# A change to a kernel

A Trainium2 kernel in raw Bass. Each change is traced through the code before it is run; then its result is given, and at the end why.

## The inputs

From the reference program:

~~~python
kernel_name = 'mk_adj_resnorm_d2_adj_r2_282e44'
~~~

The reference program's inputs, by name, type and shape:

~~~text
x: float32 [8, 1024, 128]
adj: float32 [1024, 1024]
L0_gnn_W1: float32 [128, 256]
L0_gnn_W2: float32 [256, 512]
L0_gnn_W3: float32 [512, 128]
L1_gnn_Wg0: float32 [128, 128]
L1_gnn_bg0: float32 [128]
L1_gnn_Wg1: float32 [128, 128]
L1_gnn_bg1: float32 [128]
L1_gnn_Wih: float32 [4, 512, 128]
L1_gnn_Whh: float32 [4, 512, 128]
L1_gnn_bih: float32 [4, 512]
L1_gnn_bhh: float32 [4, 512]
~~~

## The kernel

This version passes the check below. Parts that the changes do not touch are left out, as marked.

~~~python
from collections import namedtuple
from contextlib import ExitStack
import numpy as np
import concourse.bass as bass
import concourse.mybir as mybir
F32 = mybir.dt.float32
F32R = mybir.dt.float32r
I32 = mybir.dt.int32
ALU = mybir.AluOpType
ACT = mybir.ActivationFunctionType
P = 128
BANK = 512
BANKS = 8
HI, LO = 0, 1
EPS = 1e-5
LN_STEPS = 2 + 2 + 4 + 3
SKIPS = 4
GI, GF, GG, GO = range(4)
BLOCKS, RUNS = 4, 12
RUN, PITCH = 86, 88
PER_BLOCK = RUNS // BLOCKS
OPEN_BLOCK = PER_BLOCK * RUN
def node_order(n):
    return np.arange(n).reshape(n // BLOCKS, BLOCKS).T.reshape(n)
def build(nc, x, adj_t, w1, w2, w3, wg0, bg0, wg1, bg1, wih_t, whh_t, bih, bhh, out):
    B, N, F = x.shape[0], P * x.shape[2], x.shape[3]
    H1, H2 = w1.shape[1], w2.shape[1]
    MT = N // P
    HALVES = N // BANK
    K2, K3 = H1 // P, H2 // P
    PAIRS = B // 2
# ... lines 32 to 34 left out
    with ctx:
        base = (nc.sbuf_base + 63) // 64 * 64
        top = [base]
        def place(nbytes):
            at = top[0]
            top[0] += (nbytes + 63) // 64 * 64
            return at
        def sb(name, shape, dt, at=None):
            size = 4 * int(np.prod(shape[1:]))
            return nc.alloc_sbuf_tensor_at(name, shape, dt, offset=place(size) if at is None else at)
        KB = 1024
# ... lines 46 to 49 left out
        xb = sb("xb", [P, B, MT, F], F32, xb_at)
# ... lines 51 to 76 left out
        WIDE, NARROW = BANK + 2, 4 * RUN
        lstm_end = [r3_at]
        def lstm(name, shape, dt):
            at = lstm_end[0]
            lstm_end[0] += (4 * int(np.prod(shape[1:])) + 63) // 64 * 64
            return sb(name, shape, dt, at)
# ... lines 83 to 99 left out
        OUT_BEFORE_LATE = 4
# ... lines 101 to 113 left out
        NORMS = 3 * MT
        stats = sb("stats", [P, NORMS, 6], F32)
        mv = sb("mv", [P, NORMS, 2], F32)
        took_wait = sb("took_wait", [P, 2], F32)
        newton = sb("newton", [P, 3, NORMS], F32)
        assert top[0] <= nc.sbuf_usable_end
        ps = ctx.enter_context(nc.psum_tensor("ps", [P, BANKS, BANK], F32))
        def sem(name):
            return ctx.enter_context(nc.semaphore(name))
# ... lines 123 to 132 left out
        ln_step = sem("ln_step")
# ... lines 134 to 140 left out
        acc_step = sem("acc_step")
        acc_hi, acc_lo = sem("acc_hi"), sem("acc_lo")
        sum_mm, sum_hi, sum_lo = sem("sum_mm"), sem("sum_hi"), sem("sum_lo")
        bias_mm, bias_set = sem("bias_mm"), sem("bias_set")
        bias_add = sem("bias_add")
        lw_hi, lw_lo = sem("lw_hi"), sem("lw_lo")
        gate_mm = sem("gate_mm")
        gate_act = sem("gate_act")
        cell_done = sem("cell_done")
        tanh_done = sem("tanh_done")
        h_done = sem("h_done")
        runs_set = sem("runs_set")
        fin_mm = sem("fin_mm")
        fin_add = sem("fin_add")
        shift_set = sem("shift_set")
        out_ready = sem("out_ready")
        open_set = sem("open_set")
        out_early, out_done = sem("out_early"), sem("out_done")
        out_part = [sem("out_part0"), sem("out_part1"), sem("out_part2")]
        rows_done = [sem("rows_done0"), sem("rows_done1")]
        A1, P1, A2, P2, P3, A3 = HALVES, MT * H1 // BANK, HALVES * K2, HALVES * K3, 2 * HALVES, MT // 2
        A_MM = A1 + P1 + A2 + P2 + P3
        A_LO = A_MM + 1
        A_MM_PAIR, A_LO_PAIR = 2 * A_MM + A3, 2 * A_LO + A3
        A_HI = A_LO - HALVES
        A_HI_PAIR = 2 * A_HI
        PRE = ["adj0 left", "x0 first", "adj0 right", "x1 first", "x0 rest", "adj1 left", "adj1 right",
               "adj2 left", "adj2 right", "x1 rest", "adj3 left", "adj3 right", "adj4", "adj5", "adj6", "w1", "adj7",
               "w2 w3"]
        X_FIRST, HALVED = 2, 4
        A_PRE = len(PRE) - 1
        def prepared(name):
            return PRE.index(name) + 1
        H2_UNIT, S3_UNIT, TURNED = 0, 1, 2
        TAIL_UNITS = ([(H2_UNIT, 0, g) for g in range(K3)] + [(H2_UNIT, 1, 0), (H2_UNIT, 1, 1), (S3_UNIT, 0, 0), (H2_UNIT, 1, 2), (H2_UNIT, 1, 3),
                      (TURNED, 0, 0), (S3_UNIT, 1, 0), (TURNED, 1, 0)])
        assert K3 == 4 and len(TAIL_UNITS) == P2 + P3
        def tail_unit(j, *unit):
            return j * A_MM + A1 + P1 + A2 + TAIL_UNITS.index(unit)
        assert A_MM_PAIR % BANKS == 0
        def a_lo_of(q):
            if q < 0:
                return a_lo_of(q + A_MM_PAIR) - A_LO_PAIR
            if q >= 2 * A_MM:
                return 2 * A_LO + (q - 2 * A_MM) + 1
            j, r = divmod(q, A_MM)
            return j * A_LO + r + 1 + (r >= A1 + P1 + A2)
        def a_lo_of_first(q):
            if q < 0:
                return 0
            if q >= A_MM + A1:
                return a_lo_of(q)
            return q - A_MM + A1 + 2 if q >= A_MM else q + 2 + (A1 if q >= A1 else 0)
        LW = 2 * SKIPS - 1
        B_PRE = MT
        ADDED = 7
        B_MM = 8
        GB = 6
        def splits(slot):
            return slot < B - 1
        def units_of(slot):
            return [item[:2] for item in items(slot) if not isinstance(item, Step)
                    and (item[0] in ("wg0", "wg1") or item[0] in ("adj_x", "adj_h") and item[3] == MT)]
        def unit_at(slot, name, i):
            return units_of(slot).index((name, i))
        def bank_of(slot, name, half):
            if slot > 0:
                return GB + half
            return (4 if name == "adj_h" else 2) + half
        def b_lo_of(slot, name, i):
            before_it = units_of(slot)[:unit_at(slot, name, i)]
            return len(before_it) + 1 + (splits(slot) and ("adj_h", 1) in before_it)
        def split_at(slot):
            return b_lo_of(slot, "adj_h", 1) + 1
        Step = namedtuple("Step", "stream p s w0 n back held")
        WINDOWS = {1: BANK, 2: N // 2, 3: 4 * RUN, 4: 3 * RUN}
        X, Y, Z = 0, 1, 2
        def step(stream, p, s, w0=0, back=None, held=False):
            return Step(stream, p, s, w0, WINDOWS[p], (2 if stream == X else 1) if back is None else back, held)
        def finished_by(item, begun):
            begun.append(item)
            last = len(begun) - item.held
            ended, begun[:] = begun[:last], begun[last:]
            return ended
        FIRST = [("adj_x", 0, 0, 6), ("rowsum",), ("adj_x", 0, 6, 8), ("adj_x", 1, 0, 5), ("bias",), ("wg0", 0), ("adj_x", 1, 5, 8), ("adj_h", 0, 0, 2),
                 ("wg0", 1), ("adj_h", 0, 2, 4), ("adj_h", 1, 0, 4), ("weights",), ("adj_h", 0, 4, 8), ("adj_h", 1, 4, 8), ("split",), ("wg1", 0), ("wg1", 1)]
        SECOND = [("pair_stats",), ("adj_x", 0, 0, 8), ("adj_x", 1, 0, 4), step(Y, 1, 0), ("adj_x", 1, 4, 8), ("wg0", 0), ("wg0", 1),
                  step(Y, 1, 0, BANK), ("pair_root",), ("adj_h", 0, 0, 8), step(Y, 2, 0), ("adj_h", 1, 0, 8), ("split",), ("wg1", 0),
                  step(Y, 2, 1), ("wg1", 1)]
        SLOT = [step(Y, 1, 0), ("stats", 0, 8, 3), ("adj_x", 0, 0, 8), ("ahead",), step(X, 3, 0),
# ... lines 231 to 236 left out
        THIRD = [("adj_x", 0, 0, 8), step(Y, 1, 0), ("ahead",), step(X, 3, 0),
# ... lines 238 to 240 left out
                step(X, 4, 2), ("adj_h", 1, 6, 8), ("split",), ("wg1", 0), ("ahead",),
                step(X, 4, 3, held=True), ("ahead",), step(Y, 2, 0), ("wg1", 1), ("pair_scale",),
                ("ahead",), ("fin", 0, 4, 2), step(Y, 2, 1), ("fin", 4, 8, 2)]
        DRAIN = [("ahead",), ("stats", 0, 8, 3), ("adj_x", 0, 0, 8), step(Y, 1, 0), ("adj_x", 1, 0, 7),
                step(X, 3, 0), ("wg0", 0), ("adj_x", 1, 7, 8), step(X, 3, 1), step(Y, 1, 0, BANK, held=True),
                ("wg0", 1), ("root", 0, 8, 3), step(X, 3, 2), ("scale", 0, 8, 3), ("adj_h", 0, 0, 7),
                ("adj_h", 1, 0, 8), ("adj_h", 0, 7, 8), ("ahead",), step(X, 4, 0), ("wg1", 1), ("wg1", 0),
                step(Y, 2, 0)]
        LAST = [step(Z, 1, 0), step(Y, 2, 1, back=2), step(X, 4, 1, back=3, held=True),
                step(Z, 1, 0, BANK, held=True), step(Y, 3, 0, back=2, held=True), ("fin", 0, 4, 3),
                step(X, 4, 2, back=3, held=True), step(Z, 2, 0, held=True), step(Y, 3, 1, back=2),
                ("stats", 0, 2, 3), step(Z, 2, 1), step(Y, 3, 2, back=2, held=True), step(Z, 3, 0),
                ("stats", 2, 3, 3), step(X, 4, 3, back=3, held=True), step(Y, 4, 0, back=2), step(Z, 3, 1),
                step(Y, 4, 1, back=2), step(Z, 3, 2), ("ahead",), ("fin", 4, 8, 3),
                step(Y, 4, 2, back=2, held=True), step(Z, 4, 0), ("fin", 0, 4, 2), ("ahead",),
                step(Y, 4, 3, back=2, held=True), ("stats", 3, 8, 3), step(Z, 4, 1), ("busy", 6), ("fin", 4, 8, 2),
                ("stats", 0, 8, 2), step(Z, 4, 2), ("root2", 0, 8, 2), ("ahead",), ("busy", 7), step(Z, 4, 3), ("shift", 0, 8, 3),
                ("shift", 0, 8, 2), ("fin", 0, 4, 1), ("fin", 4, 8, 1), ("stats", 0, 8, 1), ("root", 0, 8, 1),
                ("shift", 6, 8, 1), ("scale", 0, 6, 1)]
        SLOTS = B + 1
        OPEN_TILES = (BLOCKS - 1) * MT // BLOCKS
        LAST_PARTS = [item[1:3] for item in LAST if not isinstance(item, Step) and item[0] in ("scale", "shift")
                      and item[3] == 1]
        BY_PARTS = B - 1 - len(rows_done)
        def rows_ready(slot, t0, t1, back):
            e = slot - back
            if e == B - 1:
                return out_part[LAST_PARTS.index((t0, t1))]
            return rows_done[e - BY_PARTS] if e >= BY_PARTS else out_ready
        def parts_of(e):
            return sum(not isinstance(item, Step) and item[0] in ("scale", "shift") and slot - item[3] == e
                       for slot, full in ((B - 1, DRAIN), (B, LAST)) for item in full)
        TWO_ROOTS = B - 2
        NORM_COLUMN = {B - 3: MT, B - 2: 0, B - 1: 2 * MT}
        def norm_column(e):
            return NORM_COLUMN.get(e, 0)
        def items(slot):
            if slot == SLOTS - 1:
                return LAST
            full = DRAIN if slot == B - 1 else (FIRST, SECOND, THIRD)[slot] if slot < 3 else SLOT
            kept = []
            for i, item in enumerate(full):
                if item == ("ahead",):
                    back = next(u for u in full[i:] if isinstance(u, Step)).back
                elif item[0] in ("rowsum", "bias", "weights", "pair_stats", "pair_root", "pair_scale"):
                    back = 0
                elif isinstance(item, Step):
                    back = item.back
                else:
                    back = item[-1] if item[0] in ("fin", "stats", "root", "root2", "scale", "shift") else 0
                if slot < back:
                    continue
                if isinstance(item, Step) and slot == 1:
                    item = item._replace(held=False)
                kept.append(item)
            return kept
        def gates_of(s):
            return (GI, GG, GO) if s == 0 else (GI, GG, GF, GO)
        def steps_of(slot):
            return [item for item in items(slot) if isinstance(item, Step)]
        def count(slot, name):
            return sum(item[0] == name for item in items(slot) if not isinstance(item, Step))
        def ends(u):
            return u.p == SKIPS and u.s == SKIPS - 1
        def cell_steps(u):
            return (2 if u.s > 0 else 0) + (0 if ends(u) else 2)
        def high_counts(slot):
            n, begun, counts = 0, [], []
            for u in steps_of(slot):
                n += 2 if u.s > 0 else 0
                for v in finished_by(u, begun):
                    n += 0 if ends(v) else 2
                    counts.append(n)
            return counts
        PER_SLOT = {
# ... lines 316 to 324 left out
        AHEAD = {k: [sum(f(m) for m in range(n)) for n in range(SLOTS + 1)] for k, f in PER_SLOT.items()}
        LOOP0 = 3
        TURNS = (B - 1 - LOOP0) // 2
        PER_TURN = {k: v[LOOP0 + 2] - v[LOOP0] for k, v in AHEAD.items()}
        assert PER_TURN["gate"] % GB == 0
        def ahead(what, slot, turn, more=0):
            n = AHEAD[what][slot] + more
            return n if turn is None else turn * PER_TURN[what] + n
        def batch_of(slot, turn, back):
            n = slot - back
            return n if turn is None else turn * 2 + n
        def slots(eng, body):
            for slot in range(LOOP0):
                body(slot, None)
            with eng.Fori(0, TURNS) as turn:
                for slot in (LOOP0, LOOP0 + 1):
                    body(slot, turn)
            for slot in range(LOOP0 + 2 * TURNS, SLOTS):
                body(slot, None)
        def before(slot, k, same):
            back, at = 0, k
            while True:
                own_steps = steps_of(slot - back)
                for i in range(at - 1, -1, -1):
                    if same(own_steps[i], back):
                        return sum(len(steps_of(slot - b)) for b in range(1, back + 1)) + k - i
                back += 1
                if slot - back < 1:
                    return None
                at = len(steps_of(slot - back))
        def needs(slot, k):
            u = steps_of(slot)[k]
            if u.s > 0:
                return before(slot, k, lambda v, b: b + v.back == u.back
                              and (v.p, v.s, v.w0) == (u.p, u.s - 1, u.w0))
            if u.p == 1:
                return None
            return before(slot, k, lambda v, b: b + v.back == u.back and (v.p, v.s) == (u.p - 1, u.p - 2))
        def high_count(slot, k):
            first = slot
            while k < 0:
                first -= 1
                k += len(steps_of(first))
            return AHEAD["cell"][first] - AHEAD["cell"][slot] + high_counts(first)[k]
        def span(u):
            return slice(0, u.n)
        def h_in(slot, back):
            return ht_last if slot - back == B - 1 else ht
        def runs_in(slot, back):
            return hw_last if slot - back == B - 1 else hw_late if slot - back == B - 2 else hw
        def full_in(slot, back):
            return hfull_last if slot - back == B - 1 else hfull_late if slot - back == B - 2 else hfull
        def rows_kept(slot, back):
            return slot - back >= B - 2
        def rows_by_node(u, slot):
            full = full_in(slot, u.back)[:]
            if u.p == 1:
                b = u.w0 * BLOCKS // N
                return full.rearrange("q (b u) -> q b u", b=BLOCKS)[:, b:b + 2, 0:N // BLOCKS]
            return full.rearrange("q (w s u) -> q s w u", w=2, s=2)[:, 1, :, 0:N // BLOCKS]
        def gates_in(stream):
            return (gates_x, gates, gates_last)[stream]
        def hstep_in(stream):
            return (hstep_x, hstep, hstep_last)[stream]
        def place_before(slot, k):
            u = steps_of(slot)[k]
            return before(slot, k, lambda v, b: v.stream == u.stream and span(v).start < span(u).stop
                          and span(u).start < span(v).stop)
        def inputs_of(u, slot, i):
            if u.p == 1:
                return h0[:, i, u.w0:u.w0 + u.n]
            if u.p == 2:
                return h_in(slot, u.back)[:, i, :].rearrange("q (w s u) -> q s w u", w=2, s=2)[:, u.s]
            return runs_in(slot, u.back)[:, i, :].rearrange("q (w s v) -> q s w v", s=u.p, v=PITCH)[:, u.s, :, 0:RUN]
        def spread(of, first, rows):
            return bass.AP(tensor=of, offset=first, ap=[[int(np.prod(of.shape[1:])), P], *rows,
                                                        [1, PER_BLOCK], [PER_BLOCK, RUN]])
        def half_of_runs(part, odd):
            return part.rearrange("q (a b s v) -> q s b a v", a=PER_BLOCK, s=2, v=PITCH)[:, odd, :, :, 0:RUN]
        def loop_slot_steps_match():
            for slot in (LOOP0, LOOP0 + 1):
                for k in range(len(steps_of(slot))):
                    assert needs(slot, k) == needs(slot + 2, k)
                    if needs(slot, k) is not None:
                        assert high_count(slot, k - needs(slot, k)) == high_count(slot + 2, k - needs(slot, k))
        loop_slot_steps_match()
        def whh(p):
            return SKIPS + p - 2
        def f32(ap):
            return ap.bitcast(F32)
        block = ctx.enter_context(nc.Block())
        @block.sync
        def _(sp):
            def load_x(j):
                sp.dma_start(xb[:, j], x[j]).then_inc(x_in[j], 16)
            for m in range(MT):
                sp.dma_start(square[:, m, :], adj_t[m * P:(m + 1) * P, :]).then_inc(adj_in[m], 16)
                if m == 0:
                    load_x(0)
                    load_x(1)
                if m == 4:
                    sp.dma_start(w0_raw[:, 0:H1], w1).then_inc(w1_in, 16)
            sp.dma_start(w0_raw[:, H1:H1 + K2 * H2].rearrange("p (k g) -> p k g", k=K2),
                         w2.rearrange("(k p) g -> p k g", p=P)).then_inc(w0_in, 16)
            sp.dma_start(w0_raw[:, H1 + K2 * H2:].rearrange("p (k g) -> p k g", k=K3),
                         w3.rearrange("(k p) g -> p k g", p=P)).then_inc(w0_in, 16)
            for b in range(2, B):
                sp.dma_start(xb[:, b], x[b]).then_inc(xr_in, 16)
            for k, small in enumerate((wg0, wg1, bg0, bg1)):
                sp.dma_start(wg_raw[:, k, :], small).then_inc(lw_in, 16)
            sp.dma_start(lb_raw[:, 0, :], bih).then_inc(lw_in, 16)
            sp.dma_start(lb_raw[:, 1, :], bhh).then_inc(lw_in, 16)
            sp.dma_start(lw_raw[:, 0:SKIPS, :], wih_t.rearrange("s f g -> f s g")).then_inc(lw_in, 16)
            sp.dma_start(lw_raw[:, SKIPS:, :], whh_t[1:].rearrange("s f g -> f s g")).then_inc(lw_in, 16)
            sp.wait_ge(a_mm, PAIRS * A_MM_PAIR - A3)
            for m in range(MT):
                sp.dma_start(adj_raw[:, m, :], adj_t[m * P:(m + 1) * P, :]).then_inc(adj_in[m], 16)
            with sp.Fori(0, OUT_BEFORE_LATE) as b:
                sp.wait_ge(out_ready, b + 2)
                sp.dma_start(out[bass.ds(b, 1)].rearrange("b p t c -> p (b t) c"),
                             xb[:, bass.ds(b, 1)].rearrange("p b t c -> p (b t) c")).then_inc(out_early, 16)
            for b in range(OUT_BEFORE_LATE, B - 1):
                if b < BY_PARTS:
                    sp.wait_ge(out_ready, b + 2)
                else:
                    sp.wait_ge(rows_done[b - BY_PARTS], parts_of(b))
                sp.dma_start(out[b], xb[:, b]).then_inc(out_done, 16)
            for v, (t0, t1) in enumerate(LAST_PARTS):
                sp.wait_ge(out_part[v], 1)
                sp.dma_start(out[B - 1][:, t0:t1, :],
                             xb[:, B - 1, t0:t1, :]).then_inc(out_done, 16)
            sp.wait_ge(out_early, 16 * OUT_BEFORE_LATE)
            sp.wait_ge(out_done, 16 * (B - 1 + len(LAST_PARTS) - OUT_BEFORE_LATE))
        @block.gpsimd
        def _(pool):
            nc.gpsimd.memset(ident_f[:], 1.0).then_inc(eye_set, 1)
            pool.wait_ge(eye_set, 1)
            nc.gpsimd.affine_select(out=ident_f[:], in_=ident_f[:], compare_op=ALU.is_equal, fill=0.0,
                                    base=0, pattern=[[-1, P]], channel_multiplier=1).then_inc(eye_set, 1)
            back = 1
            for slot in range(back, SLOTS):
                steps = steps_of(slot)
                ready = max(k for k, u in enumerate(steps) if u.p == 1 and u.back == back)
                if slot - back < B - 2:
                    ready = max([ready] + [k for k, u in enumerate(steps) if (u.p, u.s) == (4, 2)])
                if slot - back == B - 2:
                    pool.wait_ge(out_early, 16 * OUT_BEFORE_LATE)
                pool.wait_ge(h_done, AHEAD["unit"][slot] + ready + 1)
                of, to = h_in(slot, back), runs_in(slot, back)
                for i in (HI, LO):
                    last = nc.gpsimd.tensor_copy(half_of_runs(to[:, i, :], 0), f32(spread(of, i * N, [[N // 2, 2]])))
                last.then_inc(runs_set, 1)
        @block.tensor
        def _(pe):
            def product(dst, stat, mov, start, stop):
                pe.matmul(dst, stat(HI), mov(HI), start=start, stop=False)
                pe.matmul(dst, stat(HI), mov(LO), start=False, stop=False)
                return pe.matmul(dst, stat(LO), mov(HI), start=False, stop=stop)
            def adj_by(dst, src, half, m0=0, m1=MT, tile_ready=None):
                for m in range(m0, m1):
                    if tile_ready is not None:
                        tile_ready(m)
                    last = product(dst, lambda i: src(i, m),
                                   lambda i: adj[:, i, m, half * BANK:(half + 1) * BANK], m == 0, m == MT - 1)
                return last
            def pair_products(it, first=False):
                waited = [-A_PRE]
                lo_of = a_lo_of_first if first else a_lo_of
                def lo_reached(n):
                    if n > waited[0]:
                        waited[0] = n
                        pe.wait_ge(a_lo, it * A_LO_PAIR + (A_PRE + n))
                def bank_free(q):
                    if first and q < A_MM and q % BANKS in (A_MM % BANKS, A_MM % BANKS + 1):
                        lo_reached(lo_of(A_MM + q % BANKS - A_MM % BANKS))
                    elif first and A_MM <= q - BANKS < A_MM + A1:
                        lo_reached(lo_of(q - 2 * BANKS))
                    else:
                        lo_reached(lo_of(q - BANKS))
                def turn_half(j, half):
                    q = tail_unit(j, TURNED, half, 0)
                    bank_free(q)
                    lo_reached(lo_of(tail_unit(j, S3_UNIT, half, 0)))
                    for t in range(4):
                        nt = (4 * half + t) * P
                        last = pe.transpose(ps[:, q % BANKS, t * F:(t + 1) * F], s3t[:, nt:nt + P], ident_f[:])
                    last.then_inc(a_mm, 1)
                for j in range(2):
# ... lines 513 to 515 left out
                    if first:
                        def hi_by_now(name):
                            pe.wait_ge(a_hi, prepared(name))
                        def lo_by_now(name):
                            lo_reached(prepared(name) - A_PRE)
                        X0, X1 = (node, 0), (node_b, A_MM)
                        def term(elem, m, half, a, b):
                            of, q0 = elem
                            pe.matmul(ps[:, (q0 + half) % BANKS, :], of[:, a, m * P:(m + 1) * P],
                                      adj[:, b, m, half * BANK:(half + 1) * BANK],
                                      start=(m == 0 and (a, b) == (HI, HI)), stop=False)
                        def by_half(elem, m, half):
                            of, q0 = elem
                            product(ps[:, (q0 + half) % BANKS, :], lambda i: of[:, i, m * P:(m + 1) * P],
                                    lambda i: adj[:, i, m, half * BANK:(half + 1) * BANK],
                                    False, True).then_inc(a_mm, 1)
                        for m in range(MT) if j == 0 else ():
                            names = ([f"adj{m} left", f"adj{m} right"] if m < HALVED else [f"adj{m}"] * HALVES)
# ... lines 534 to 592 left out
                            def x_tile(i, m):
                                return node[:, i, m * P:(m + 1) * P]
# ... lines 595 to 619 left out
                            def h1_ready(m):
                                lo_reached(lo_of(h1_unit + m // per))
# ... lines 622 to 663 left out
            IDLE = (3, 2)
            def idle_products(n):
                for _ in range(n):
                    pe.matmul(ps[:, BANKS - 3, :], s3[:, HI, 0, 0, :],
                              s3[:, HI, 0:2].rearrange("p t j c -> p (t j c)"), start=True, stop=True)
# ... lines 669 to 674 left out
            def bias_product(dst, stat, mov, start):
                return pe.matmul(dst, stat, mov, start=start, stop=True)
            def pe_slot(slot, turn):
                waited = [-B_MM - 1]
                def lo_reached(n):
                    if n > waited[0]:
                        waited[0] = n
                        pe.wait_ge(b_lo, ahead("lo", slot, turn, B_PRE + n))
                def bank_free(name, i):
                    mine = units_of(slot)
                    held = [u for u in mine[:unit_at(slot, name, i)] if bank_of(slot, *u) == bank_of(slot, name, i)]
                    if held:
                        lo_reached(b_lo_of(slot, *held[-1]))
                    elif slot == 2:
                        lo_reached(b_lo_of(1, "wg1", i) - PER_SLOT["lo"](1))
                    elif slot >= 3:
                        pe.wait_ge(fin_add, ahead("fin", slot, turn, i - 1))
                def mm_unit(name, half):
                    return ps[:, bank_of(slot, name, half), :]
                if slot == 1:
                    pe.wait_ge(a_lo, A_PRE + PAIRS * A_LO_PAIR)
                def hi_reached(n):
                    pe.wait_ge(b_hi, ahead("lo", slot, turn, B_PRE + n))
                k, gate, n_fin, begun = 0, 0, 0, False
                for item in items(slot):
# ... lines 700 to 707 left out
                        def gate_bank(a):
                            return ps[:, (AHEAD["gate"][slot] + gate + a) % GB, 0:u.n]
                        def gate_bank_free(a):
                            n = gate + a + 1 - GB
                            if AHEAD["gate"][slot] + n > 0:
                                pe.wait_ge(gate_act, ahead("gate", slot, turn, n))
                        def h_ready():
                            pe.wait_ge(h_done, ahead("unit", slot, turn, k - reads + 1))
                        def high_ready():
                            pe.wait_ge(cell_step, ahead("cell", slot, turn, high_count(slot, k - reads)))
                        def gate_products(weight, state, start, stop, low_ready=None):
                            def term(a, i, j, last=False):
                                done = pe.matmul(gate_bank(a), lw[:, i, weight, names[a] * F:(names[a] + 1) * F],
                                                 state(j), start=start and (i, j) == (HI, HI), stop=stop and last)
                                if stop and last:
                                    done.then_inc(gate_mm, 1)
# ... lines 724 to 757 left out
                        def tile_split(m):
                            pe.wait_ge(b_lo, m + 1)
# ... lines 760 to 811 left out
                        def h_tile_ready(m):
                            lo_reached(b_lo_of(slot, "wg0", m // 4))
# ... lines 814 to 817 left out
                    elif item[0] == "wg1":
# ... lines 819 to 826 left out
                        pe.matmul(mm_unit("wg1", half), wgs[:, HI, 1, :], z[:, LO, cols],
                                  start=False, stop=True).then_inc(b_mm, 1)
                    elif item[0] == "busy":
                        pe.wait_ge(gate_act, ahead("gate", slot, turn, gate))
                        for _ in range(item[1]):
                            pe.matmul(ps[:, (AHEAD["gate"][slot] + gate + 4) % GB, :], wgs[:, HI, 0, :],
                                      lw[:, HI, 0, :], start=True, stop=True)
                    elif item[0] == "fin":
                        _, t0, t1, back = item
                        if t1 <= OPEN_TILES:
                            pe.wait_ge(open_set, batch_of(slot, turn, back) + 1)
                        else:
                            last_step = before(slot, k, lambda w, b: b + w.back == back and w.p == SKIPS
                                               and w.s == SKIPS - 1)
                            pe.wait_ge(h_done, ahead("unit", slot, turn, k - last_step + 1))
                        if slot < B:
                            lo_reached(b_lo_of(slot, "wg1", n_fin))
                            assert n_fin < 2
                        else:
                            lo_reached(0)
                            if n_fin > 1:
                                pe.wait_ge(fin_add, ahead("fin", slot, turn, n_fin - 1))
                        for t in range(t0, t1):
                            at = t // 2 * OPEN_BLOCK + t % 2 * P
                            last = pe.transpose(ps[:, GB + n_fin % 2, (t - t0) * F:(t - t0 + 1) * F],
                                                full_in(slot, back)[:, at:at + P], ident_f[:])
                        last.then_inc(fin_mm, 1)
                        n_fin += 1
            slots(pe, pe_slot)
        @block.scalar
        def _(act):
            def x_hi(batch, done):
                src = xb[:, batch:batch + 1] if isinstance(batch, int) else xb[:, bass.ds(batch, 1)]
                nc.scalar.activation(node[:, HI, :], src.rearrange("p b t c -> p (b t c)"),
                                     ACT.Copy).then_inc(done, 1)
            squares = [0]
            def square_here(m, cols):
                act.wait_ge(adj_in[m], 16)
                nc.scalar.activation(square[:, m, cols], square[:, m, cols], ACT.Square).then_inc(sq_act, 1)
                squares[0] += 1
                act.wait_ge(sq_act, squares[0])
            def adj_hi(m, cols):
                nc.scalar.activation(adj[:, HI, m, cols], square[:, m, cols], ACT.Copy).then_inc(a_hi, 1)
            def x_part_hi(dst, src):
                nc.scalar.activation(dst, src.rearrange("p t c -> p (t c)"), ACT.Copy).then_inc(a_hi, 1)
# ... lines 872 to 915 left out
                    def hi_part(dst, func):
                        act.wait_ge(a_mm, mm0 + (q + 1))
                        nc.scalar.activation(dst, ps[:, (j * A_MM + q) % BANKS, :], func).then_inc(a_hi, 1)
# ... lines 919 to 951 left out
            for m in range(MT):
                act.wait_ge(adj_in[m], 32)
                if m < MT - 1:
                    act.wait_ge(adj_used, (PAIRS - 1) * (MT - 1) + (m + 1))
                else:
                    act.wait_ge(a_mm, PAIRS * A_MM_PAIR)
                nc.scalar.activation(adj[:, HI, m, :], adj_raw[:, m, :], ACT.Copy).then_inc(b_hi, 1)
            act.wait_ge(acc_step, ADDED - 1)
            nc.scalar.activation(h0[:, HI, :], tile_sum[:], ACT.Copy).then_inc(acc_hi, 1)
            def act_slot(slot, turn):
                def hi_part(name, half, dst, func):
                    act.wait_ge(b_mm, ahead("mm", slot, turn, unit_at(slot, name, half) + 1))
                    nc.scalar.activation(dst, ps[:, bank_of(slot, name, half), :], func).then_inc(b_hi, 1)
                k, gate, begun, n_ended, n_shift = 0, 0, [], 0, 0
                for item in items(slot):
# ... lines 967 to 1013 left out
                    elif item[0] == "shift":
# ... lines 1015 to 1018 left out
                        for t in range(*item[1:3]):
                            rows = xb[:, b:b + 1, t, :] if isinstance(b, int) else xb[:, bass.ds(b, 1), t, :]
                            rows = rows.rearrange("p b c -> p (b c)")
                            last = nc.scalar.activation(rows, rows, ACT.Identity, bias=newton[:, 2, col + t:col + t + 1],
                                                        scale=newton[:, 1, col + t:col + t + 1])
                        last.then_inc(rows_ready(slot, *item[1:]), 1)
            slots(act, act_slot)
        @block.vector
        def _(dve):
            def lo_part(dst, src, hi, done):
                nc.vector.tensor_tensor(dst, src, f32(hi), ALU.subtract).then_inc(done, 1)
            def lo_relu(dst, src, hi, done):
                nc.vector.scalar_tensor_tensor(out=dst, in0=src, scalar=0.0, in1=f32(hi), op0=ALU.max,
                                               op1=ALU.subtract).then_inc(done, 1)
            def pick(b, n):
                return slice(b, b + n) if isinstance(b, int) else bass.ds(b, n)
            def x_lo(batch, done):
                src = xb[:, batch:batch + 1] if isinstance(batch, int) else xb[:, bass.ds(batch, 1)]
                lo_part(node[:, LO, :], src.rearrange("p b t c -> p (b t c)"), node[:, HI, :], done)
            def row_stats(groups):
                nc.vector.memset(took_wait[:, 0:1], 0.0)
                for g, rows in groups:
                    last = nc.vector.bn_stats(stats[:, g, :], rows)
                return last
            def group_stats(groups, at, free=None):
                row_stats(groups).then_inc(ln_step, 1)
                dve.wait_ge(ln_step, at + 1)
                if free is not None:
                    dve.wait_ge(*free)
                nc.vector.memset(took_wait[:, 1:2], 0.0)
                for g, _ in groups:
                    last = nc.vector.bn_aggr(mv[:, g, :], stats[:, g, :])
                last.then_inc(ln_step, 1)
# ... lines 1052 to 1078 left out
            def scale_rows(groups, at, done):
                dve.wait_ge(ln_step, at + LN_STEPS)
                for g, rows in groups:
                    last = nc.vector.tensor_scalar(rows, rows, mv[:, g, 0:1], newton[:, 1, g:g + 1],
                                                   ALU.subtract, ALU.mult)
                last.then_inc(done, 1)
            def square_part(landed, m, cols):
                dve.wait_ge(landed, 16)
                nc.vector.tensor_tensor(square[:, m, cols], square[:, m, cols], square[:, m, cols],
                                        ALU.mult).then_inc(sq_done, 1)
            def adj_lo(m, cols):
                lo_part(adj[:, LO, m, cols], square[:, m, cols], adj[:, HI, m, cols], a_lo)
            def x_part_lo(dst, src, hi):
                lo_part(dst, src.rearrange("p t c -> p (t c)"), hi, a_lo)
# ... lines 1093 to 1140 left out
                    def bank():
                        return ps[:, (j * A_MM + q) % BANKS, :]
                    def hi_ready():
                        dve.wait_ge(a_hi, hi0 + (n_hi + 1))
# ... lines 1145 to 1191 left out
            def pair_sums(it):
                for u in range(A3):
                    q = 2 * A_MM + u
                    dve.wait_ge(a_mm, it * A_MM_PAIR + (q + 1))
                    rows = xb[:, pick(it * 2, 2), 2 * u:2 * u + 2, :]
                    nc.vector.tensor_tensor(rows, rows, ps[:, q % BANKS, :].rearrange(
                        "p (t j c) -> p j t c", t=2, j=2), ALU.add).then_inc(a_lo, 1)
            def pair_rows(it):
                return [(MT * j + t, xb[:, pick(it * 2 + j, 1), t, :].rearrange("p b c -> p (b c)"))
                        for j in range(2) for t in range(MT)]
            def pair_stats(it):
                dve.wait_ge(a_lo, it * A_LO_PAIR + (A_PRE + A_LO_PAIR))
                group_stats(pair_rows(it), it * LN_STEPS)
# ... lines 1205 to 1217 left out
            nc.vector.tensor_scalar(brow[:], f32(bparts[:, HI, :, :]), sel[:, 2:3], None,
                                    ALU.mult).then_inc(own, 1)
            dve.wait_ge(own, 3)
            nc.vector.scalar_tensor_tensor(out=brow[:].rearrange("p a c -> p (a c)"),
# ... lines 1222 to 1228 left out
            for m in range(MT):
                for n in range(1 if m == 0 else m + 2, min(m + 3, ADDED)):
# ... lines 1231 to 1233 left out
                    nc.vector.tensor_tensor(tile_sum[:], adj_raw[:, 0, :] if n == 1 else tile_sum[:],
                                            adj_raw[:, n, :], ALU.add).then_inc(acc_step, 1)
                dve.wait_ge(b_hi, m + 1)
                lo_part(adj[:, LO, m, :], adj_raw[:, m, :], adj[:, HI, m, :], b_lo)
# ... lines 1238 to 1241 left out
            def dve_slot(slot, turn):
                def hi_ready(n):
                    dve.wait_ge(b_hi, ahead("lo", slot, turn, B_PRE + n))
                gate, n_cell, n_fin, n_norm, begun, n_ended = 0, 0, 0, 0, [], 0
                def in_place(u, g):
                    return gates_in(u.stream)[:, g, span(u)]
                def step_reached(n):
                    dve.wait_ge(cell_step, ahead("cell", slot, turn, n))
                for item in items(slot):
                    if isinstance(item, Step) or item == ("end",):
                        if isinstance(item, Step):
                            u = item
                            def work(g):
                                return in_place(u, g)
# ... lines 1256 to 1263 left out
                            if u.s == 0:
                                nc.vector.tensor_tensor(work(4), work(GI), work(GG), ALU.mult).then_inc(cell_done, 1)
                            else:
                                nc.vector.tensor_tensor(work(GI), work(GI), work(GG), ALU.mult).then_inc(cell_step, 1)
                                dve.wait_ge(gate_act, ahead("gate", slot, turn, gate + 3))
                                nc.vector.tensor_tensor(work(GF), work(GF), work(4), ALU.mult).then_inc(cell_step, 1)
                                n_cell += 2
                                step_reached(n_cell)
                                nc.vector.tensor_tensor(work(4), work(GI), work(GF), ALU.add).then_inc(cell_done, 1)
                            gate += len(gates_of(u.s))
                            ended = finished_by(u, begun)
# ... lines 1275 to 1277 left out
                        for v in ended:
# ... lines 1279 to 1281 left out
                            if ends(v):
                                block = full_in(slot, v.back)[:, (BLOCKS - 1) * OPEN_BLOCK:]
                                nc.vector.tensor_tensor(
                                    block.rearrange("q (v a) -> q a v", a=PER_BLOCK),
                                    h.rearrange("q (a v) -> q a v", a=PER_BLOCK),
                                    tanh.rearrange("q (a v) -> q a v", a=PER_BLOCK), ALU.mult).then_inc(h_done, 1)
                                continue
                            kept = rows_kept(slot, v.back)
                            if kept and v.p < 3 and v.s == v.p - 1:
                                h, tanh = (part.rearrange("q (b u) -> q b u", b=2) for part in (h, tanh))
                                rows = rows_by_node(v, slot)
                                nc.vector.tensor_tensor(rows, h, tanh, ALU.mult).then_inc(cell_step, 1)
                                h = rows
                            else:
                                nc.vector.tensor_tensor(h, h, tanh, ALU.mult).then_inc(cell_step, 1)
                            step_reached(n_cell + 1)
                            if v.s < v.p - 1:
# ... lines 1299 to 1317 left out
                            if kept and (v.p, v.s) == (3, 2):
                                rows = bass.AP(tensor=full_in(slot, v.back), offset=2 * OPEN_BLOCK,
                                               ap=[[BLOCKS * OPEN_BLOCK, P], [1 - OPEN_BLOCK, BLOCKS - 1],
                                                   [PER_BLOCK, RUN]])
                                nc.vector.tensor_copy(rows, h[:, 0:BLOCKS - 1]).then_inc(open_set, 1)
                            lo_part(lo, h, hi, h_done)
                            n_cell += 2
                            if (v.p, v.s) == (3, 2) and not kept:
# ... lines 1326 to 1329 left out
                                nc.vector.tensor_tensor(full_in(slot, v.back)[:].rearrange(
                                    "q (b v a) -> q b a v", b=BLOCKS, a=PER_BLOCK)[:, 0:BLOCKS - 1], hi, lo,
                                    ALU.add).then_inc(open_set, 1)
                        continue
                    if item[0] == "weights":
# ... lines 1335 to 1347 left out
                    elif item[0] == "rowsum":
# ... lines 1349 to 1351 left out
                        nc.vector.tensor_scalar(rowsum[:], f32(h0[:, HI, :]), sel[:, 0:1], None,
                                                ALU.mult).then_inc(own, 1)
                        dve.wait_ge(own, own_pre + 1)
                        nc.vector.scalar_tensor_tensor(
                            out=rowsum[:], in0=f32(h0[:, LO, :]), scalar=sel[:, 1:2], in1=f32(rowsum[:]),
                            op0=ALU.mult, op1=ALU.add).then_inc(sum_lo, 1)
                    elif item[0] == "wg0":
                        if slot == 0:
                            dve.wait_ge(bias_set, 1 + item[1])
                        dve.wait_ge(b_mm, ahead("mm", slot, turn, unit_at(slot, "wg0", item[1]) + 1))
                        unit = ps[:, bank_of(slot, *item[:2]), :]
                        nc.vector.tensor_tensor(unit, unit, bias0[item[1]][:], ALU.add).then_inc(bias_add, 1)
                        hi_ready(b_lo_of(slot, "wg0", item[1]))
                        lo_relu(node[:, LO, cols], ps[:, bank_of(slot, *item[:2]), :], node[:, HI, cols], b_lo)
                    elif item[0] == "adj_h" and item[3] == MT:
                        hi_ready(b_lo_of(slot, "adj_h", item[1]))
                        lo_part(z[:, LO, cols], ps[:, bank_of(slot, *item[:2]), :], z[:, HI, cols], b_lo)
                    elif item[0] == "split":
                        hi_ready(b_lo_of(slot, "adj_h", 1) + 1)
                        x_lo(batch_of(slot, turn, -1), b_lo)
                    elif item[0] == "wg1":
                        hi_ready(b_lo_of(slot, "wg1", item[1]))
                        lo_relu(h0[:, LO, cols], ps[:, bank_of(slot, *item[:2]), :], h0[:, HI, cols], b_lo)
                    elif item[0] == "fin":
                        _, t0, t1, back = item
                        dve.wait_ge(fin_mm, ahead("fin", slot, turn, n_fin + 1))
                        rows = xb[:, pick(batch_of(slot, turn, back), 1), t0:t1, :].rearrange(
                            "p b t c -> p (b t c)")
                        nc.vector.tensor_tensor(rows, rows, ps[:, GB + n_fin % 2, 0:(t1 - t0) * F],
                                                ALU.add).then_inc(fin_add, 1)
                        n_fin += 1
                    elif item[0] in ("stats", "root", "root2", "scale", "shift"):
                        b = batch_of(slot, turn, item[-1])
                        t0, t1 = item[1:3]
                        e = slot - item[-1]
                        col = norm_column(e)
                        groups = [(col + t, xb[:, pick(b, 1), t, :].rearrange("p b c -> p (b c)")) for t in range(t0, t1)]
                        at = PAIRS * LN_STEPS + ahead("norm", slot, turn, n_norm)
                        if item[0] == "stats":
                            dve.wait_ge(fin_add, ahead("fin", slot, turn, n_fin))
                            free = (out_ready, e if e == TWO_ROOTS else b + 1)
                            group_stats(groups, at, free if t0 == 0 and e < B - 1 else None)
                            n_norm += 2
                        elif item[0] == "root":
                            inverse_root(groups, at - 2)
                            n_norm += LN_STEPS - 2
                        elif item[0] == "root2":
                            assert e == TWO_ROOTS
                            inverse_root([(g, None) for g in range(2 * MT)], at - 2)
                            n_norm += LN_STEPS - 2
                        elif item[0] == "scale":
                            scale_rows(groups, at - LN_STEPS, rows_ready(slot, *item[1:]))
                        else:
                            dve.wait_ge(ln_step, at)
                            nc.vector.scalar_tensor_tensor(
                                out=newton[:, 2, col + t0:col + t1], in0=mv[:, col + t0:col + t1, 0], scalar=-1.0,
                                in1=newton[:, 1, col + t0:col + t1],
                                op0=ALU.mult, op1=ALU.mult).then_inc(shift_set, 1)
            slots(dve, dve_slot)
def kernel(x, adj, L0_gnn_W1, L0_gnn_W2, L0_gnn_W3, L1_gnn_Wg0, L1_gnn_bg0, L1_gnn_Wg1, L1_gnn_bg1,
           L1_gnn_Wih, L1_gnn_Whh, L1_gnn_bih, L1_gnn_bhh):
    import concourse.bacc as bacc
    from concourse.bass_utils import run_bass_kernel_spmd
    def rows(b):
        return np.broadcast_to(b, (P, b.shape[0]))
    def per_feature(b):
        return np.asarray(b).reshape(SKIPS, 4, P).transpose(2, 0, 1).reshape(P, SKIPS * 4)
# ... lines 1419 to 1429 left out
    for name, a in host.items():
        a = np.ascontiguousarray(a)
        arrays[f"in_{name}"] = a
        args.append(nc.dram_tensor(f"in_{name}", a.shape, mybir.dt.from_np(a.dtype), kind="ExternalInput").ap())
    out = nc.dram_tensor("out_0", (b, P, n // P, f), F32, kind="ExternalOutput").ap()
# ... lines 1435 to 1438 left out
~~~

## The check

Each version is built for the chip and then run in the instruction-level simulator with its race detector on. The run must end, and the outputs must be finite and agree with the reference within bounds. A version can fail by a data race, a semaphore race, a deadlock, NaN or inf, wrong values, a read of memory that it has not written, or a refusal by the build. The simulator fills memory that was never written with NaN and refuses most reads of bytes that still belong to an earlier tile. The race detector takes semaphore waits and drains, with what follows from them, as order. Queue order serves between TensorE's matmuls and transposes, except in the row-tile case below; on another engine it does not order a compute instruction's write after an earlier compute instruction's read, whatever the distance. It also counts as data races, when nothing orders them, two engines on one PSUM bank and 32-partition quadrant, reads included; two matmuls from different row tiles of one tiling mode into one bank and quadrant; and two Pool instructions in which different Q7 cores both read or both write the same 16 partitions, the cores being counted from each operand's start partition. A wait on an engine's compute instruction covers its earlier compute instructions. Most reads of SBUF or PSUM bytes last written under another tensor's name are refused, padding included.

## Change 1, to the kernel above

~~~diff
--- before.py
+++ after.py
@@ -153,6 +153,7 @@
         fin_mm = sem("fin_mm")
         fin_add = sem("fin_add")
         shift_set = sem("shift_set")
+        pool_add = sem("pool_add")
         out_ready = sem("out_ready")
         open_set = sem("open_set")
         out_early, out_done = sem("out_early"), sem("out_done")
@@ -253,10 +254,12 @@
                 ("stats", 2, 3, 3), step(X, 4, 3, back=3, held=True), step(Y, 4, 0, back=2), step(Z, 3, 1),
                 step(Y, 4, 1, back=2), step(Z, 3, 2), ("ahead",), ("fin", 4, 8, 3),
                 step(Y, 4, 2, back=2, held=True), step(Z, 4, 0), ("fin", 0, 4, 2), ("ahead",),
-                step(Y, 4, 3, back=2, held=True), ("stats", 3, 8, 3), step(Z, 4, 1), ("busy", 6), ("fin", 4, 8, 2),
-                ("stats", 0, 8, 2), step(Z, 4, 2), ("root2", 0, 8, 2), ("ahead",), ("busy", 7), step(Z, 4, 3), ("shift", 0, 8, 3),
-                ("shift", 0, 8, 2), ("fin", 0, 4, 1), ("fin", 4, 8, 1), ("stats", 0, 8, 1), ("root", 0, 8, 1),
-                ("shift", 6, 8, 1), ("scale", 0, 6, 1)]
+                step(Y, 4, 3, back=2, held=True), ("stats", 3, 8, 3), ("stats", 0, 4, 2), step(Z, 4, 1), ("ahead",),
+                ("fin", 4, 8, 2), ("stats", 4, 8, 2), step(Z, 4, 2), ("root2", 0, 8, 2), ("ahead",),
+                ("fin", 0, 4, 1), ("busy", 3), step(Z, 4, 3, held=True), ("fin", 4, 6, 1), ("stats", 0, 2, 1),
+                ("end",), ("shift", 0, 8, 2), ("shift", 0, 8, 3), ("stats", 2, 6, 1), ("fin", 6, 8, 1),
+                ("stats", 6, 8, 1), ("root", 0, 8, 1), ("shift", 5, 8, 1), ("scale", 0, 5, 1)]
+        POOL_ADDS = ()
         SLOTS = B + 1
         OPEN_TILES = (BLOCKS - 1) * MT // BLOCKS
         LAST_PARTS = [item[1:3] for item in LAST if not isinstance(item, Step) and item[0] in ("scale", "shift")
@@ -268,12 +271,18 @@
                 return out_part[LAST_PARTS.index((t0, t1))]
             return rows_done[e - BY_PARTS] if e >= BY_PARTS else out_ready
         def parts_of(e):
-            return sum(not isinstance(item, Step) and item[0] in ("scale", "shift") and slot - item[3] == e
+            return sum(not isinstance(item, Step) and item[0] in ("scale", "shift", "pool_scale") and slot - item[3] == e
                        for slot, full in ((B - 1, DRAIN), (B, LAST)) for item in full)
         TWO_ROOTS = B - 2
         NORM_COLUMN = {B - 3: MT, B - 2: 0, B - 1: 2 * MT}
         def norm_column(e):
             return NORM_COLUMN.get(e, 0)
+        def pool_adds(slot, item):
+            return slot == B and item[1:] in POOL_ADDS
+        def adds_so_far(slot, n_fin):
+            first = [item for item in items(slot) if item[0] == "fin"][:n_fin]
+            by_pool = sum(pool_adds(slot, item) for item in first)
+            return by_pool, n_fin - by_pool
         def items(slot):
             if slot == SLOTS - 1:
                 return LAST
@@ -287,7 +296,7 @@
                 elif isinstance(item, Step):
                     back = item.back
                 else:
-                    back = item[-1] if item[0] in ("fin", "stats", "root", "root2", "scale", "shift") else 0
+                    back = item[-1] if item[0] in ("fin", "stats", "root", "root2", "scale", "shift", "pool_scale") else 0
                 if slot < back:
                     continue
                 if isinstance(item, Step) and slot == 1:
@@ -474,6 +483,29 @@
                 for i in (HI, LO):
                     last = nc.gpsimd.tensor_copy(half_of_runs(to[:, i, :], 0), f32(spread(of, i * N, [[N // 2, 2]])))
                 last.then_inc(runs_set, 1)
+            n_fin, n_norm = 0, 0
+            for item in items(B):
+                if item[0] == "fin":
+                    _, t0, t1, back = item
+                    if pool_adds(B, item):
+                        pool.wait_ge(fin_mm, AHEAD["fin"][B] + n_fin + 1)
+                        rows = xb[:, B - back, t0:t1, :].rearrange("p t c -> p (t c)")
+                        nc.gpsimd.tensor_tensor(rows, rows, ps[:, GB + n_fin % 2, 0:(t1 - t0) * F],
+                                                ALU.add).then_inc(pool_add, 1)
+                    n_fin += 1
+                elif item[0] == "stats":
+                    n_norm += 2
+                elif item[0] in ("root", "root2"):
+                    n_norm += LN_STEPS - 2
+                elif item[0] == "pool_scale":
+                    _, t0, t1, back = item
+                    pool.wait_ge(ln_step, PAIRS * LN_STEPS + AHEAD["norm"][B] + n_norm)
+                    for t in range(t0, t1):
+                        g = norm_column(B - back) + t
+                        rows = xb[:, B - back, t, :]
+                        last = nc.gpsimd.tensor_scalar(rows, rows, mv[:, g, 0:1], newton[:, 1, g:g + 1],
+                                                       ALU.subtract, ALU.mult)
+                    last.then_inc(rows_ready(B, t0, t1, back), 1)
         @block.tensor
         def _(pe):
             def product(dst, stat, mov, start, stop):
@@ -844,8 +876,11 @@
                             assert n_fin < 2
                         else:
                             lo_reached(0)
-                            if n_fin > 1:
-                                pe.wait_ge(fin_add, ahead("fin", slot, turn, n_fin - 1))
+                            by_pool, by_dve = adds_so_far(slot, n_fin - 1) if n_fin > 1 else (0, 0)
+                            if by_pool:
+                                pe.wait_ge(pool_add, by_pool)
+                            if by_dve:
+                                pe.wait_ge(fin_add, ahead("fin", slot, turn, by_dve))
                         for t in range(t0, t1):
                             at = t // 2 * OPEN_BLOCK + t % 2 * P
                             last = pe.transpose(ps[:, GB + n_fin % 2, (t - t0) * F:(t - t0 + 1) * F],
@@ -1374,6 +1409,9 @@
                         lo_relu(h0[:, LO, cols], ps[:, bank_of(slot, *item[:2]), :], h0[:, HI, cols], b_lo)
                     elif item[0] == "fin":
                         _, t0, t1, back = item
+                        if pool_adds(slot, item):
+                            n_fin += 1
+                            continue
                         dve.wait_ge(fin_mm, ahead("fin", slot, turn, n_fin + 1))
                         rows = xb[:, pick(batch_of(slot, turn, back), 1), t0:t1, :].rearrange(
                             "p b t c -> p (b t c)")
@@ -1388,7 +1426,11 @@
                         groups = [(col + t, xb[:, pick(b, 1), t, :].rearrange("p b c -> p (b c)")) for t in range(t0, t1)]
                         at = PAIRS * LN_STEPS + ahead("norm", slot, turn, n_norm)
                         if item[0] == "stats":
-                            dve.wait_ge(fin_add, ahead("fin", slot, turn, n_fin))
+                            by_pool, by_dve = adds_so_far(slot, n_fin) if slot == B else (0, n_fin)
+                            if by_pool:
+                                dve.wait_ge(pool_add, by_pool)
+                            if by_dve:
+                                dve.wait_ge(fin_add, ahead("fin", slot, turn, by_dve))
                             free = (out_ready, e if e == TWO_ROOTS else b + 1)
                             group_stats(groups, at, free if t0 == 0 and e < B - 1 else None)
                             n_norm += 2
~~~

### Trace

1. The hunks in order.
 - `pool_add` is a new semaphore.
 - The tail of `LAST` is reordered. `("stats",0,8,2)` splits into (0,4) and (4,8). An `("ahead",)` is added after `step(Z,4,1)`. `("busy",6)` goes and `("busy",7)` becomes 3. `step(Z,4,3)` becomes held, with an `("end",)`. `("fin",4,8,1)` splits into (4,6) and (6,8). The batch B-1 stats split into three, and its output parts become (5,8) and (0,5). The two eight-tile shifts swap. `POOL_ADDS = ()`.
 - `parts_of` and `items` learn "pool_scale". `pool_adds` and `adds_so_far` are new.
 - Pool gets a second loop over `items(B)`.
 - PE `fin`: the wait on `fin_add` is rewritten for slot B (PSUM banks 6 and 7).
 - DVE `fin`: a skip for pool adds.
 - DVE `stats`: the wait on `fin_add` is rewritten for every slot and guarded by `if by_dve`.

2. Does Pool touch PSUM? `nc.gpsimd.tensor_tensor(rows, rows, ps[...])` would be illegal, since Pool has no PSUM access. `item[1:] in ()` is always false, so the line is never issued. `LAST` holds no "pool_scale", so `tensor_scalar` is never issued either. Steps compare `item[0]`, an int, with strings, which is harmless. The Pool loop emits nothing, and `pool_add` is neither incremented nor waited on.

3. The PE fin waits in slot B. The fins are n_fin 0..6: (0,4,3), (4,8,3), (0,4,2), (4,8,2), (0,4,1), (4,6,1), (6,8,1), in banks 6,7,6,7,6,7,6. At n_fin = 2 `adds_so_far(slot,1)` gives (0,1), so the wait is AHEAD+1 and bank 6 is free. At n_fin = 6 it gives (0,5): add 4, the last reader of bank 6, is done. These are the old values `n_fin - 1`.

4. Are the tiles ready? OPEN_TILES = 3*8//4 = 6, so (0,4,1) and (4,6,1) wait `open_set >= B`, which is met by `step(Z,3,2)`. Tile 5 reads from 2*258+128 up to 772, inside block 2. The held Z 4,3 result writes only from column 3*258 = 774. The bytes are disjoint. (6,8,1) waits `h_done` at the last step; on DVE `("end",)` comes before that fin's add, so there is no cycle on the printed lines.

5. Held step and "end". DVE prints `item == ("end",)`. The tanh on ScalarE is in the left-out part of act_slot, so its handling of "end" cannot be read. On the queue order of `LAST`, "end" precedes both shifts, so ScalarE need not wait on `shift_set` before that tanh. `high_counts` lacks an entry for Z 4,3 only; its predecessor Z 4,2 still has one, which is all that `high_count` asks for.

6. The added "ahead" after Z 4,1. `gate_bank_free(a)` needs at most gate-2 activations, two of Z 4,1's four, and these depend on nothing later in PE's queue. `("busy",3)` waits for all gates and uses bank offset +4, apart from the opened +0..+3. Closed, as far as the bank functions are printed.

7. Norm counts in slot B: stats 2,4,6,8,10; root2 19; stats 21; the shifts wait 21; stats 23, 25; root 34; `shift(5,8,1)` waits 34; the scale gets at-11 = 23 and waits 23+11 = 34. They agree. For (0,4,2), `free` is `out_ready >= B-2`, already reached in DRAIN, and (4,8,2) follows it in the same stream.

8. Output parts: LAST_PARTS = [(5,8),(0,5)], using `out_part[0]` and `[1]`, one increment each, waited as 1. `parts_of(B-3)` and `parts_of(B-2)` are both 1. The `out_done` total stays 16*(B-1+2-4). The swapped shifts signal different `rows_done` semaphores, so only timing moves.

9. The DVE stats wait in other slots. Before: `dve.wait_ge(fin_add, ahead("fin", slot, turn, n_fin))`, issued even at n_fin = 0, where it means AHEAD["fin"][slot], all adds of earlier slots. Now `by_pool, by_dve = ... (0, n_fin)`, then `if by_dve:`. With n_fin = 0 the wait is gone. Which slots have stats before any fin? `SLOT` has it second, after `step(Y,1,0)`. `DRAIN` starts `("ahead",), ("stats",0,8,3)`.

10. Is the SLOT case covered otherwise? The rows of batch slot-3 got their adds in slot-1 with back 2. First comes `step(Y,1,0)`, which is not held: DVE issues `work(4)` with `cell_done`, then `nc.vector.tensor_tensor(h, h, tanh, ALU.mult).then_inc(cell_step, 1)` and `step_reached(n_cell + 1)`. That waits on a DVE instruction later than the add, and such a wait covers earlier ones. Closed for SLOT.

11. Is the DRAIN case covered? Slot B-1: DVE has no branch for "ahead", so its first work is stats(0,8,3) for batch B-4. That batch's adds are the back-2 fins of slot B-2. The tail of SLOT is left out; THIRD, its sibling, ends `("fin",0,4,2), step(Y,2,1), ("fin",4,8,2)`. With such a tail the last DVE instruction of slot B-2 is `tensor_tensor(rows, rows, ps[...], ALU.add).then_inc(fin_add, 1)`, writing xb[B-4] tiles 4..7. Next come `memset(took_wait[:, 0:1])` and `bn_stats(stats[:, g, :], rows)` over tiles 0..7, with no wait in between: `group_stats` waits `ln_step` only after the bn_stats, and `free` comes later still.

12. Does queue order serve? The Trainium skill's VectorE page says that the DRAIN between ops does not make a same-engine read after write safe and that a semaphore does; it also says that one intervening op removes the stale read on silicon. The check takes waits and drains as order and grants queue order only to TensorE. The memset and four bn_stats in between would probably keep values right, but they are no wait. Could another engine's wait help? PE waits on `fin_add` in slot B-1 at `bank_free`, but DVE waits on nothing from PE before these stats. The add of tiles 4..7 and the bn_stats reads of them are unordered.

13. Slot B: `("stats",0,2,3)` follows `("fin",0,4,3)`, so n_fin = 1 and the wait is issued. Every later stats there has n_fin >= 2. PAIRS stats wait on `a_lo`, untouched.

14. Weighing. The reordering of LAST keeps its counts, banks and tiles. The one lost order is the `fin_add` wait at n_fin = 0, which matters in DRAIN, where no step stands before the stats. The remaining doubts are the unseen tail of SLOT (a self-wait after the last fin would cover it) and the unseen handling of "end" on ScalarE. The forecast is a data race on xb[B-4] between the DVE add and bn_stats at the start of slot B-1.

Verdict before the run: it fails with a data race (chance of passing: 27 in 100).

### Result

The version failed with a data race.

~~~text
RaceCondition: Single-core race (core 0)
READ(xb_51) without proper synchronization with prior op WRITE(xb_51) which is DVE instruction #1023, but this READ is only synchronized with DVE instructions through #1021.
Prior Instruction I-7537 : DVE TensorTensor out=[dt.float32@xb_51_set:R[DVE_tmp_7542][[8192, 128], [1, 512]]] in=[dt.float32@xb_51_set:R[DVE_tmp_7542][[8192, 128], [1, 512]], dt.float32@ps_set+3584:[[4096, 128], [1, 512]]] op=AluOpType.add  update:S[fin_add]++1
Current Instruction I-7551 : DVE BNStats out=[dt.float32@stats_96_set+24:[[144, 128], [1, 6]]] in=[dt.float32@xb_51_set+4608:[[8192, 128], [1, 128]]] 
~~~

## Trying a fix

Steps 9 to 12 found this fault. I-7537 is the `fin_add` add from bank 7 (3584 = 7*512); I-7551 reads xb+4608, batch 4 tile 4. The unguarded wait supplies the order in every slot; PE's `if by_dve` loses no wait.

~~~diff
--- before.py
+++ after.py
@@ -1430,6 +1430,5 @@
                             if by_pool:
                                 dve.wait_ge(pool_add, by_pool)
-                            if by_dve:
-                                dve.wait_ge(fin_add, ahead("fin", slot, turn, by_dve))
+                            dve.wait_ge(fin_add, ahead("fin", slot, turn, by_dve))
                             free = (out_ready, e if e == TWO_ROOTS else b + 1)
                             group_stats(groups, at, free if t0 == 0 and e < B - 1 else None)
~~~

At n_fin = 0 the wait asks for AHEAD["fin"][slot] again, so the last add of slot 6 is complete before the DRAIN stats read batch 4. The count depends only on earlier DVE work and cannot deadlock. Elsewhere by_dve keeps its value. The remaining risk is a second fault in the reordered LAST, chiefly in ScalarE's left-out handling of "end". Chance of passing: 90 in 100.

The patched version passed the check.

The run confirms that the unguarded wait removes the reported race and that no second fault shows; the patched version was not run on a chip. For the check the patch cures the fault: it restores the order that stood before the change. It gives up the `if by_dve` guard at the stats and no other part of the change. With `POOL_ADDS` empty, PE's guard drops no wait. ScalarE's handling of "end" is in left-out lines, so the forecast could not read it.

## Why change 1 failed

The deciding rule, from the check, is that DVE queue order is not order; before the change, the self-wait on the carried-over `fin_add` total supplied it. On the chip the Trainium skill's VectorE page calls a same-engine read after write unsafe without a semaphore, but measured that one intervening DVE op removes the stale read. Here a memset and four `bn_stats` intervene, so harm is unlikely; not run.

On a chip. Only the checker objects to this; by the code and the pages no harm to the result on a chip follows (not run).

The trace in hindsight. The forecast was right, and by the reported cause. Steps 9 and 11 decided it. Step 13 has one slip: in `LAST`, `("stats", 2, 3, 3)` stands before `("fin", 4, 8, 3)`, so it too has n_fin = 1, not at least 2. Its wait is still issued, so the conclusion holds. Step 11 leaned on THIRD for the left-out tail of SLOT; the message settles that doubt, since DVE is synchronized only through the instruction two before the add. Step 5's doubt about ScalarE's "end" is eased by the patched version, which keeps that item and the held step and passed. Step 12's view that the intervening ops protect the values stays unrun.

To carry over. When a wait on a running total gains an `if count:` guard, check whether a local count of zero still stood for a nonzero total carried over from earlier slots, and find the first reader in each slot that relied on it.
